# A change to a kernel

A Trainium2 kernel in Tile. Each change is traced through the code before it is run; then its result is given, and at the end why.

## The inputs

From the reference program:

~~~python
kernel_name = 'mk_seq_preln_d2_jaxref_r4_9938b0'
~~~

The reference program's inputs, by name, type and shape:

~~~text
L0_attn_x: float32 [4, 1024, 256]
L0_attn_W_qkv: float32 [256, 768]
L0_attn_W_out: float32 [256, 256]
L0_ffn_gate_w: float32 [256, 8]
L0_ffn_gate_b: float32 [8]
L0_ffn_rw1: float32 [8, 256, 512]
L0_ffn_rb1: float32 [8, 512]
L0_ffn_rw2: float32 [8, 256, 512]
L0_ffn_rb2: float32 [8, 512]
L0_ffn_rw3: float32 [8, 512, 256]
L0_ffn_rb3: float32 [8, 256]
L0_ffn_sw1: float32 [2, 256, 512]
L0_ffn_sb1: float32 [2, 512]
L0_ffn_sw2: float32 [2, 256, 512]
L0_ffn_sb2: float32 [2, 512]
L0_ffn_sw3: float32 [2, 512, 256]
L0_ffn_sb3: float32 [2, 256]
L1_attn_wq: float32 [256, 256]
L1_attn_bq: float32 [256]
L1_attn_wk: float32 [256, 256]
L1_attn_bk: float32 [256]
L1_attn_wv: float32 [256, 256]
L1_attn_bv: float32 [256]
L1_attn_wo: float32 [256, 256]
L1_attn_bo: float32 [256]
L1_attn_gamma: float32 [256]
L1_attn_beta: float32 [256]
L1_ffn_gate_w: float32 [256, 8]
L1_ffn_experts: float32 [8, 256, 256]
~~~

## The kernel

This version passes the check below. Parts that the changes do not touch are left out, as marked.

~~~python
from contextlib import ExitStack
import concourse.bass as bass
import concourse.tile as tile
from concourse import mybir
from concourse._compat import with_exitstack
from concourse.masks import make_identity
F32 = mybir.dt.float32
F32R = mybir.dt.float32r
BF16 = mybir.dt.bfloat16
I32 = mybir.dt.int32
U32 = mybir.dt.uint32
AF = mybir.ActivationFunctionType
ALU = mybir.AluOpType
AX = mybir.AxisListType
PSUM = bass.MemoryType.PSUM
P = 128
D = 256
NB = 4
S = 1024
NT = NB * S // P
UT = 4
UN = UT * P
NU = NT // UT
H = 16
DH = 16
WIN = 64
E = 8
FF = 512
NF = FF // P
CAP = S // E
# ... lines 31 to 67 left out
):
    nc = tc.nc
    mm = nc.tensor.matmul
# ... lines 71 to 80 left out
    def mm_on(*args, **kw):
        return on_tensor(nc.tensor.matmul, *args, **kw)
    def turn_on(*args, **kw):
        return on_tensor(nc.tensor.transpose, *args, **kw)
    const = ctx.enter_context(tc.tile_pool(name="const", bufs=1))
    small = ctx.enter_context(tc.tile_pool(name="small", bufs=3))
    work = ctx.enter_context(tc.tile_pool(name="work", bufs=3))
    banks = ctx.enter_context(ExitStack())
    sets = {}
    def open_banks(**sizes):
        banks.close()
        sets.clear()
        for name, n in sizes.items():
            sets[name] = banks.enter_context(
                tc.tile_pool(name=f"ps_{name}", bufs=n, space=PSUM)
            )
    def open_pairs():
        open_banks(two=3, acc=1, misc=1)
    def two_banks():
        return sets["two"].tile([P, 1024], F32, tag="two", name="two")
# ... lines 101 to 106 left out
        two = two_banks()
# ... lines 108 to 112 left out
    open_banks(one=7, acc=1)
    def one_bank():
        if "one" in sets:
            return lone_bank("one")
        turns.append(0)
        return acc_bank() if len(turns) % 2 else misc_bank()
    turns = []
    x_rows = x_in.rearrange("b s d -> (b s) d")
    out_rows = out.rearrange("b s d -> (b s) d")
    x_t = []
# ... lines 123 to 126 left out
    ident = const.tile([P, P], F32, tag="ident", name="ident")
# ... lines 128 to 137 left out
        base=-DH,
        pattern=[[-32, 4], [0, 32]],
        channel_multiplier=1,
    )
    minus_row = const.tile([P, 1], F32, tag="minus_row", name="minus_row")
    nc.vector.tensor_reduce(minus_row, dsel, AX.X, ALU.max, negate=True)
# ... lines 144 to 150 left out
    first_w.append(first_pool.tile([P, NF, D], F32, name="first2"))
# ... lines 152 to 173 left out
        for kc in range(2):
# ... lines 175 to 180 left out
        for kc in range(2):
# ... lines 182 to 191 left out
        rows = slice(0, 32 * len(tokens))
# ... lines 193 to 195 left out
        rows = slice(0, 32 * n)
# ... lines 197 to 260 left out
    with ExitStack() as lc:
        wpool = lc.enter_context(tc.tile_pool(name="a0_w", bufs=1))
        pool = lc.enter_context(tc.tile_pool(name="a0", bufs=2))
        ST = S // P
        LAG = 2
# ... lines 266 to 270 left out
        with tc.tile_pool(name="a0_raw", bufs=1) as rpool:
# ... lines 272 to 318 left out
        for n, row in enumerate((minus_row, first_row)):
# ... lines 320 to 486 left out
        def weigh(i: int):
# ... lines 488 to 514 left out
            for ab in range(2):
                heads = pt[:, 2 * ab : 2 * ab + 2].rearrange("p r g o c -> p (r g) o c")
                for h in range(2):
                    rows = slice(WIN * h, WIN * h + WIN)
                    for o in range(2):
                        part = heads[rows, :, o]
                        if o == h:
                            nc.gpsimd.affine_select(
                                out=part, in_=part, compare_op=ALU.is_ge, fill=0.0,
                                base=0, pattern=[[0, 8], [1, WIN]], channel_multiplier=-1,
# ... lines 525 to 527 left out
                        else:
                            nc.gpsimd.affine_select(
                                out=part, in_=part, compare_op=ALU.is_ge, fill=0.0,
                                base=-1, pattern=[[0, 8], [-1, WIN]], channel_multiplier=1,
# ... lines 532 to 573 left out
        AHEAD = 3
        EARLY = NT - UT - 4
        job, middle, late = [], [], []
# ... lines 577 to 596 left out
        def end_ffn():
# ... lines 598 to 600 left out
            unit = shared_steps(E, first_w, 0, glu, lambda f: glu[:, f, :])
# ... lines 602 to 623 left out
        for _ in project(0):
# ... lines 625 to 639 left out
        for i in range(NT + LAG + 2):
            last, m = i - LAG, i + AHEAD
# ... lines 642 to 660 left out
            if middle:
                next(middle[0])
                late.append(middle.pop())
            if AHEAD <= m - 1 < NT:
# ... lines 665 to 671 left out
            if 0 <= last < NT:
                sums(last, pts.pop(last), oT_ps)
                oTs[last] = work.tile([P, 512], F32, tag="oT", name="oT0", bufs=2)
                nc.scalar.copy(oTs[last], oT_ps)
        for _ in early_job:
            pass
        in_turn.clear()
        open_pairs()
    def paced(ins, other):
        tc.add_manual_dep(
            ins,
            other.name,
            mybir.DependencyInfo(mybir.DependencyClass.Sync, mybir.DependencyReason.DATA),
            reason="pace",
        )
# ... lines 687 to 696 stand in the diff
    expert_no_i = fpool.tile([P, E], I32, name="expert_no_i")
# ... lines 698 to 720 stand in the diff
    ffn0 = ExitStack()
    with ExitStack() as lc:
        wpool = ffn0.enter_context(tc.tile_pool(name="f0_w", bufs=1))
        spool = ffn0.enter_context(tc.tile_pool(name="f0_s", bufs=1))
        pool = ffn0.enter_context(tc.tile_pool(name="f0", bufs=2))
        f0pool = pool
# ... lines 727 to 743 left out
        for k in range(2):
            t = pool.tile([P, D], F32, tag="yr0", name="sb3_k", bufs=7)
# ... lines 746 to 752 left out
        nc.gpsimd.iota(down_i, pattern=[[-1, E]], base=E, channel_multiplier=0)
# ... lines 754 to 757 left out
        nc.gpsimd.affine_select(
            out=before_m, in_=before_m, compare_op=ALU.is_ge, fill=0.0,
            base=-1, pattern=[[1, P]], channel_multiplier=-1,
# ... lines 761 to 764 left out
        nc.gpsimd.iota(full_i, pattern=[[P, NT]], base=0, channel_multiplier=0)
# ... lines 766 to 780 left out
        def choose():
            def t2(name):
                return small.tile([P, NT, 1], F32, tag=f"{name}_g", name=name)
# ... lines 784 to 814 left out
        def shared(e: int, weights, u: int):
            glu = f0pool.tile([P, NF, UN], F32, tag="glu", name="glu")
            return shared_steps(
                e, weights, u, glu,
                lambda f: f0pool.tile([P, UN], F32, tag="act", name="act", bufs=3),
# ... lines 820 to 841 left out
        for _ in range(2):
            for done in shared(E, first_w, next(first_units)):
                keep(done, 1)
        ps = one_bank()
# ... lines 846 to 869 left out
        tiles = wpool.tile([P, 2, E], F32, name="tiles")
# ... lines 871 to 948 left out
        for job in todo:
# ... lines 950 to 1001 left out
        def up(xbT, ws, nt: int, n: int):
# ... lines 1003 to 1005 left out
            for f0 in range(0, NF, fs):
# ... lines 1007 to 1018 left out
                for ff in range(fs):
                    f = f0 + ff
                    act = pool.tile([P, BT], F32, tag="act", name="act_b", bufs=3)
                    nc.scalar.activation(
# ... lines 1023 to 1025 left out
                        bias=b_blk[0][:, f, n : n + 1],
# ... lines 1027 to 1062 left out
        last = None
        for m, (t0, nt, n) in enumerate(order):
            ws, b3_t, _ = ahead
# ... lines 1066 to 1072 left out
            last = glu, ws[2], b3_t, t0, nt
# ... lines 1074 to 1079 left out
    def wait(n: int):
        for _ in range(n):
            yield 0
    def gate_steps(i0: int, i1: int, bank, lag: int):
        std = small.tile([P, NT], F32, tag="std", name="std")
        nc.scalar.activation(std[:, i0:i1], mv_all[:, i0:i1, 1], AF.Sqrt, bias=eps_t)
        yield from wait(lag)
        nc.vector.reciprocal(rstd_all[:, i0:i1], std[:, i0:i1])
        yield from wait(lag)
# ... lines 1089 to 1101 left out
        yield from wait(2 * lag)
        xTs = []
        for j in range(0, i1 - i0, 2):
            pair = xns[j : j + 2]
            ps = bank()
            for h, xn in enumerate(pair):
                for kc in range(2):
                    c = (2 * h + kc) * P
                    turn_on(ps[:, c : c + P], xn[:, kc * P : (kc + 1) * P], ident)
            xT = gpool.tile([P, 4, P], F32, tag="xTg", name="xTg")
            n = 2 * len(pair)
            nc.scalar.copy(xT[:, :n, :].rearrange("p k t -> p (k t)"), ps[:, : n * P])
            xTs += [xT[:, 2 * h : 2 * h + 2, :] for h in range(len(pair))]
            yield 1
        yield from wait(lag)
        across = gates_across(bank(), gw1, [lambda kc, xT=xT: xT[:, kc, :] for xT in xTs])
        yield 1
        yield from wait(lag)
        nc.vector.tensor_scalar(
            gates[:, i0:i1, :],
            gates_down(bank(), across, i1 - i0),
            CLIP,
            None,
            ALU.max,
# ... lines 1126 to 1213 stand in the diff
        top_v = pool.tile([P, 4, 8], F32, tag="top_v", name="top_v", bufs=1)
        top_i = pool.tile([P, 4, 8], U32, tag="top_i", name="top_i", bufs=1)
        top_f = pool.tile([P, 4, 8], F32, tag="top_f", name="top_f", bufs=1)
        rounds = CAP // 8
        def of_round(k: int):
            return slice(32 * (k // 4), 32 * (k // 4) + 32), k % 4
        last = []
        def behind(do, *args, **kw):
            with ExitStack() as order:
                for ins in last:
                    order.enter_context(tc.issue_after(ins))
                last[:] = [do(*args, **kw).ins]
        for k in range(rounds):
            q, a = of_round(k)
            behind(nc.vector.max, out=top_v[q, a, :], in_=cur[q, a, :])
            yield 0
            if k + 1 < rounds:
                q1, a1 = of_round(k + 1)
                behind(
                    nc.vector.match_replace,
                    out=cur[q1, a1, :], in_to_replace=top_v[q, a, :], in_values=cur[q, a, :],
                    imm_value=-1.0,
                )
                yield 0
            if (k + 1) % (rounds // parts):
                continue
            part = (k + 1) * parts // rounds - 1
            rows = slice(part * P // parts, (part + 1) * P // parts)
            for a in range(4):
                behind(
                    nc.vector.max_index,
                    out=top_i[rows, a, :], in_max=top_v[rows, a, :], in_values=cur[rows, a, :],
                )
# ... lines 1247 to 1253 stand in the diff
                    for h in range(parts):
                        row = 64 * h + 32 * (j % 2) if parts == 2 else 32 * j
# ... lines 1256 to 1271 stand in the diff
            chosen[g, part] = slot_gate, slot_tok, slot_row
            after()
            yield 1
# ... lines 1275 to 1281 stand in the diff
                in_=xn_d[b][:, :],
                in_offset=bass.IndirectOffsetOnAxis(ap=slots[2][:, n : n + 1], axis=0),
            )
            xgs.append(xg)
        newest["rows"] = ga.ins
        return xgs
    def turned(xgs, pool):
        ps = one_bank()
        for h, xg in enumerate(xgs):
            for kc in range(2):
                c = (2 * h + kc) * P
                nc.tensor.transpose(ps[:, c : c + P], xg[:, kc * P : (kc + 1) * P], ident)
# ... lines 1294 to 1301 stand in the diff
                for kc in range(2):
                    mm(
                        ps[:, h * D : (h + 1) * D],
                        lhsT=xgT[:, 2 * h + kc, :],
                        rhs=w_all[:, (2 * m + h) % E, kc, :],
                        start=(kc == 0),
                        stop=(kc == 1),
                    )
            for h in range(2):
                b, e = divmod(2 * m + h, E)
                yg = pool.tile([P, D], F32, tag="yg", name="yg", bufs=4)
                nc.scalar.activation(
# ... lines 1314 to 1327 stand in the diff
            if part:
                order.enter_context(tc.issue_after(newest["ranks"]))
            xgT = turned(xgs, pool)
        ps = two_banks()
        for c in range(2):
            for kc in range(2):
                for h in range(2):
                    half = slice(64 * h, 64 * h + 64)
# ... lines 1336 to 1403 stand in the diff
        apool = lc.enter_context(tc.tile_pool(name="a1_e", bufs=2, side="right"))
        dram = lc.enter_context(tc.tile_pool(name="a1_d", bufs=2, space=bass.MemoryType.DRAM))
        HN = S // H
        HU = UN // HN
        NP = NT
# ... lines 1409 to 1413 left out
        for n, w in enumerate((wq, wk)):
# ... lines 1415 to 1417 left out
            nc.vector.tensor_scalar(
                w_t.rearrange("p k (d c) -> p k d c", c=H),
                w_raw.rearrange("p k (c d) -> p k d c", d=DH),
                1.0 if n else DH**-0.5, None, ALU.mult,
# ... lines 1422 to 1424 left out
        for n, b in enumerate((bq, bk)):
# ... lines 1426 to 1429 left out
        ps = one_bank()
# ... lines 1431 to 1440 left out
        HR = 4 * DH
# ... lines 1442 to 1457 left out
        newest = {}
        def project(u: int):
            xnT = normed[u] = apool.tile([P, 2, UN], F32, tag="xnT", name="xnT_a1", bufs=1)
            for jp in range(UT // 2):
# ... lines 1462 to 1469 left out
                yield from wait(3)
# ... lines 1471 to 1481 left out
            for n, w_t in enumerate(wqk_t):
# ... lines 1483 to 1493 left out
                for g in range(2):
                    bias = b_col[:, 2 * n + g : 2 * n + g + 1]
# ... lines 1496 to 1535 left out
        def load(p: int):
            u, i = divmod(p, UT)
            q_st, k_st = q_ring[p % RING].bitcast(F32), k_ring[p % RING].bitcast(F32)
            for hh in range(2):
# ... lines 1540 to 1542 left out
                for m in range(2):
                    row = HR * hh + 2 * DH * m
# ... lines 1545 to 1549 left out
        def maxima(p: int, j: int, kk: int, tops):
            q_st, k_st = q_ring[p % RING], k_ring[p % RING]
            if "one" in sets and kk:
                whole, sc = [], bank_pair()
            else:
                two = two_banks().rearrange("p (h c) -> p h c", h=2)
                whole, sc = [two], [two[:, 0], two[:, 1]]
            for hh in range(2):
                rows = slice(HR * hh, HR * hh + HR)
# ... lines 1559 to 1565 left out
            if whole:
                last = nc.vector.tensor_reduce(tops[:, :, j, kk], whole[0], AX.X, ALU.max)
            else:
                for hh in range(2):
                    last = nc.vector.tensor_reduce(
# ... lines 1571 to 1595 left out
        def scores(p: int, k: int, rp: int):
            q_st, k_st = q_ring[p % RING], k_ring[p % RING]
            sc = bank_pair()
            cols = slice(rp * 512, (rp + 1) * 512)
            for top in range(2):
                for hh in range(2):
                    rows = slice(HR * hh, HR * hh + HR)
# ... lines 1603 to 1667 left out
        def finish(i0: int, ys):
            n = len(ys)
            lag = 2 if i0 + n < NT else 0
            mv = small.tile([P, 4, 2], F32, tag="mv1", name="mv1")
            for j in range(n):
                st = small.tile([P, 6], F32, tag="st", name="st")
# ... lines 1674 to 1676 left out
            yield from wait(lag)
            std = small.tile([P, 4], F32, tag="std1", name="std1")
            nc.scalar.activation(std[:, :n], mv[:, :n, 1], AF.Sqrt, bias=eps_t)
            yield from wait(lag)
            rstd = small.tile([P, 4], F32, tag="rstd1", name="rstd1")
            nc.vector.reciprocal(rstd[:, :n], std[:, :n])
            yield from wait(lag)
            for j in range(n):
                x = x_t[i0 + j]
                v = nc.gpsimd if lag else nc.vector
                v.tensor_scalar(
                    ys[j], ys[j], mv[:, j, 0:1], rstd[:, j : j + 1], ALU.subtract, ALU.mult
                )
                v.tensor_tensor(ys[j], ys[j], gamma_b, ALU.mult)
                v.tensor_tensor(ys[j], ys[j], beta_b, ALU.add)
                v.tensor_tensor(x, x, ys[j], ALU.add)
                yield from wait(lag)
            yield from wait(2 * lag)
            for j in range(n):
                note(i0 + j)
# ... lines 1697 to 1733 stand in the diff
        def step(jobs) -> int:
            while jobs:
                did = next(jobs[0], None)
                if did is not None:
                    return did
                jobs.pop(0)
            return 0
        def some(idle: bool):
            with ExitStack() as behind:
                for ins in newest.values():
                    behind.enter_context(tc.issue_after(ins))
                step(between)
                step(aside)
                if step(outs) or step(projects) or step(gating) or idle:
                    step(sort)
        def all_of(jobs):
            while jobs:
                step(jobs)
        top_parts, noted = {}, []
        def maxima_step(m: int, kk: int):
            p, j = divmod(m, KT)
            if p >= NP:
                return
            if j == 0 and kk == 0:
                top_parts[p] = small.tile([P, 2, KT, 2], F32, tag="tops", name="tops")
            maxima(p, j, kk, top_parts[p])
            if j == KT - 1 and kk == 1:
                if "one" in sets:
                    noted.append(p)
                else:
                    max_rows(p, top_parts.pop(p))
# ... lines 1765 to 1771 stand in the diff
                in_=ys_d[:, :],
                in_offset=bass.IndirectOffsetOnAxis(ap=slots[k][:, i : i + 1], axis=0),
            )
            if behind is not None:
                paced(ga.ins, behind)
            landing.append((i, k, yr))
        def take(lag: int):
            while len(landing) > lag:
                i, k, yr = landing.pop(0)
                nc.vector.scalar_tensor_tensor(
                    x_t[i], yr, weight[k][:, i, :], x_t[i], ALU.mult, ALU.add
# ... lines 1783 to 1789 left out
        def fetches():
            note_some()
            yield 0
            for i, k in to_fetch:
                fetch(i, k, newest["scalar"])
                yield from wait(2)
                take(2)
                note_some()
            yield from wait(4)
# ... lines 1799 to 1834 left out
        for _ in beside:
            pass
        ffn0.close()
        gpool = fc.enter_context(tc.tile_pool(name="f1", bufs=2))
# ... lines 1839 to 1849 left out
        for _ in values(0):
# ... lines 1851 to 1855 left out
        aside.append(fetches())
        before, oT_ps = None, None
        open_banks(one=5, two=1, acc=1)
        in_turn.append("all")
        for s in range(NP * KT + 1):
            p, k = divmod(s, KT)
            if k == 0:
# ... lines 1863 to 1866 left out
                if p + 3 < NP:
                    load(p + 3)
                if p % UT == 3 and p + 5 < NP:
# ... lines 1870 to 1875 left out
            noted.clear()
            for half in range(2 if p < NP else 0):
                pts.append(scores(p, k, half))
                maxima_step(s + AHEAD, half)
            for half in range(2 if s else 0):
                sums(*divmod(s - 1, KT), half, before, oT_ps)
# ... lines 1882 to 1888 stand in the diff
                nc.scalar.copy(
                    oT.rearrange("p g h n -> p h g n"),
                    oT_ps.rearrange("p (h g n) -> p h g n", h=2, g=4),
                )
                outs.append(put_out(p - 1, oT))
        in_turn.clear()
        open_pairs()
        all_of(outs)
        while between or gating or sort or aside:
            for jobs in (between, gating, sort, aside):
                step(jobs)
    with ExitStack() as lc:
        wpool = lc.enter_context(tc.tile_pool(name="f2_w", bufs=1))
        pool = lc.enter_context(tc.tile_pool(name="f2", bufs=2))
        w_all = wide[:, :4].rearrange("p u k t -> p (u k t)").rearrange(
            "p (e k f) -> p e k f", e=E, k=2
        )
        nc.sync.dma_start(out=w_all, in_=experts.rearrange("e (k p) f -> p e k f", p=P))
        place_i = wide[:, 4].rearrange("p k t -> p (k t)").bitcast(I32)
        paced(
            nc.gpsimd.iota(place_i, pattern=[[1, S]], base=0, channel_multiplier=0).ins, last_xn[0]
# ... lines 1910 to 2017 stand in the diff
    "L0_ffn_rw1", "L0_ffn_rb1", "L0_ffn_rw2", "L0_ffn_rb2", "L0_ffn_rw3", "L0_ffn_rb3",
    "L0_ffn_sw1", "L0_ffn_sb1", "L0_ffn_sw2", "L0_ffn_sb2", "L0_ffn_sw3", "L0_ffn_sb3",
    "L1_attn_wq", "L1_attn_bq", "L1_attn_wk", "L1_attn_bk", "L1_attn_wv", "L1_attn_bv",
    "L1_attn_wo", "L1_attn_bo", "L1_attn_gamma", "L1_attn_beta",
    "L1_ffn_gate_w", "L1_ffn_experts",
]
_OUTS = [((NB, S, D), "float32")]
def kernel(**inputs):
# ... lines 2026 to 2028 left out
    from concourse import mybir as _mybir
    from concourse.bass_utils import run_bass_kernel_spmd as _run
    nc = _bacc.Bacc("TRN2", target_bir_lowering=False, num_devices=1)
    arrays, args = {}, []
    for name in _INS:
        a = _np.ascontiguousarray(inputs[name])
        arrays[f"in_{name}_dram"] = a
        args.append(nc.dram_tensor(f"in_{name}_dram", a.shape, _mybir.dt.from_np(a.dtype), kind="ExternalInput").ap())
    for i, (shape, dtype) in enumerate(_OUTS):
        dt = _mybir.dt.from_np(_np.dtype(dtype))
        args.append(nc.dram_tensor(f"out_{i}_dram", shape, dt, kind="ExternalOutput").ap())
# ... lines 2040 to 2044 left out
~~~

## The check

Each version is built for the chip and then run in the instruction-level simulator with its race detector on. The run must end, and the outputs must be finite and agree with the reference within bounds. A version can fail by a data race, a semaphore race, a deadlock, NaN or inf, wrong values, a read of memory that it has not written, or a refusal by the build. The simulator fills memory that was never written with NaN and refuses most reads of bytes that still belong to an earlier tile. Tile gives a tile its slot at its first write; tiles of one tag take their slots in the order in which the code first writes them, while other ready work may be reordered; a deadlock over slots is found when the kernel is built.

## Change 1, to the kernel above

~~~diff
--- before.py
+++ after.py
@@ -687,10 +687,8 @@
     fc = ctx.enter_context(ExitStack())
     fpool = fc.enter_context(tc.tile_pool(name="f1_w", bufs=1))
     fdram = fc.enter_context(tc.tile_pool(name="f1_d", bufs=1, space=bass.MemoryType.DRAM))
-    GB = 2
-    GE = GB * E
     TB = S // P
-    GT = GB * TB
+    SEQS = (range(NB - 1), range(NB - 1, NB))
     gw1 = fpool.tile([P, 2, 32], F32, name="gw1")
     nc.vector.memset(gw1, 0.0)
     nc.sync.dma_start(out=gw1[:, :, :E], in_=gate1_w.rearrange("(k p) e -> p k e", p=P))
@@ -698,23 +696,14 @@
     nc.gpsimd.iota(expert_no_i, pattern=[[1, E]], base=0, channel_multiplier=0)
     expert_no = fpool.tile([P, 1, E], F32, name="expert_no")
     nc.vector.tensor_copy(expert_no[:, 0, :], expert_no_i)
-    first_slot = fpool.tile([P, 1, E], F32, name="first_slot")
-    nc.vector.tensor_scalar(first_slot, expert_no, float(CAP), -1.0, ALU.mult, ALU.add)
-    place1_i = fpool.tile([P, 1], I32, name="place1_i")
-    nc.gpsimd.iota(place1_i, pattern=[[0, 1]], base=1, channel_multiplier=1)
-    place1 = fpool.tile([P, 1], F32, name="place1")
-    nc.vector.tensor_copy(place1, place1_i)
     gates = fpool.tile([P, NT, E], F32, name="gates")
     xn_d = [fdram.tile([S, D], F32, name=f"xn_d{b}") for b in range(NB)]
-    y_d = [fdram.tile([E * CAP + 1, D], F32, name=f"y_d{b}") for b in range(NB)]
-    rank_d = [fdram.tile([S * E, 1], F32, name=f"rank_d{b}") for b in range(GB)]
-    none = fpool.tile([P, S * E // P], F32, name="none")
+    y_d = [fdram.tile([(1 + CAP) * E, D], F32, name=f"y_d{b}") for b in range(NB)]
+    none = fpool.tile([4, D // 4], F32, name="none")
     nc.gpsimd.memset(none, 0.0)
-    for b in range(GB):
-        nc.gpsimd.dma_start(out=rank_d[b].rearrange("(p n) o -> p (n o)", p=P), in_=none)
     for b in range(NB):
         nc.gpsimd.dma_start(
-            out=y_d[b][E * CAP :, :].rearrange("o (p n) -> (o p) n", p=4), in_=none[:4, :]
+            out=y_d[b][E - 1 : E, :].rearrange("o (p n) -> (o p) n", p=4), in_=none
         )
     ones1 = fpool.tile([P, P], F32, name="ones1")
     nc.gpsimd.memset(ones1, 1.0)
@@ -1126,88 +1115,48 @@
         )
         yield 1
     def share_steps(g: int, bank, lag: int):
-        mine = gates[:, g * GT : (g + 1) * GT, :]
-        by_seq = mine.rearrange("p (b t) e -> p b t e", b=GB)
+        n = len(SEQS[g])
+        mine = gates[:, SEQS[g][0] * TB : (SEQS[g][-1] + 1) * TB, :]
+        by_seq = mine.rearrange("p (b t) e -> p b t e", b=n)
         for _ in range(8):
-            part = small.tile([P, GB, E], F32, tag="part", name="part")
+            part = gpool.tile([P, n, E], F32, tag=f"part{g}", name="part")
             nc.vector.tensor_reduce(part, by_seq.rearrange("p b t e -> p b e t"), AX.X, ALU.add)
             for _ in range(lag):
                 yield 0
             ps = bank()
             mm_on(
-                ps[:, :GE], lhsT=ones1, rhs=part.rearrange("p b e -> p (b e)"),
+                ps[:, : n * E], lhsT=ones1, rhs=part.rearrange("p b e -> p (b e)"),
                 start=True, stop=True,
             )
-            rc = small.tile([P, GB, 1, E], F32, tag="rc", name="rc")
-            nc.vector.reciprocal(rc[:, :, 0, :], ps[:, :GE].rearrange("p (b e) -> p b e", b=GB))
-            nc.vector.tensor_tensor(by_seq, by_seq, rc.to_broadcast([P, GB, TB, E]), ALU.mult)
-            rsum = small.tile([P, GT, 1], F32, tag="rsum", name="rsum")
+            rc = gpool.tile([P, n, 1, E], F32, tag=f"rc{g}", name="rc")
+            nc.vector.reciprocal(
+                rc[:, :, 0, :], ps[:, : n * E].rearrange("p (b e) -> p b e", b=n)
+            )
+            nc.vector.tensor_tensor(by_seq, by_seq, rc.to_broadcast([P, n, TB, E]), ALU.mult)
+            rsum = gpool.tile([P, n * TB, 1], F32, tag=f"rsum{g}", name="rsum")
             nc.vector.tensor_reduce(rsum[:, :, 0], mine, AX.X, ALU.add)
             nc.vector.reciprocal(rsum, rsum)
-            nc.vector.tensor_tensor(mine, mine, rsum.to_broadcast([P, GT, E]), ALU.mult)
+            nc.vector.tensor_tensor(
+                mine, mine, rsum.to_broadcast([P, n * TB, E]), ALU.mult
+            )
             yield 1
-    def choose_steps(g: int, bank, chosen, after):
-        by_tile = gpool.tile([P, TB, GE], F32, tag="by_tile", name="by_tile", bufs=1)
-        nc.vector.tensor_copy(
-            by_tile.rearrange("p t (b e) -> p t b e", b=GB),
-            gates[:, g * GT : (g + 1) * GT, :].rearrange("p (b t) e -> p t b e", b=GB),
-        )
-        yield 0
-        cur = gpool.tile([GE, S], F32, tag="cur", name="cur")
-        for hf in range(2):
-            ps = bank()
-            for t in range(TB // 2):
-                turn_on(
-                    ps[:GE, t * P : (t + 1) * P], by_tile[:, hf * TB // 2 + t, :], ident
-                )
-            nc.vector.tensor_copy(cur[:, hf * 512 : (hf + 1) * 512], ps[:GE, :])
-            yield 1
-        top_v = gpool.tile([GE, CAP], F32, tag="top_v", name="top_v", bufs=1)
-        top_i = gpool.tile([GE, CAP], U32, tag="top_i", name="top_i", bufs=1)
-        for k in range(CAP // 8):
-            eight = slice(8 * k, 8 * k + 8)
-            nc.vector.max(out=top_v[:, eight], in_=cur)
-            yield 0
-            nc.vector.max_index(out=top_i[:, eight], in_max=top_v[:, eight], in_values=cur)
-            yield 0
-            if k < CAP // 8 - 1:
-                nxt = gpool.tile([GE, S], F32, tag="cur", name="cur")
-                nc.vector.match_replace(
-                    out=nxt, in_to_replace=top_v[:, eight], in_values=cur, imm_value=-1.0
-                )
-                cur = nxt
-                yield 0
-        top_f = gpool.tile([GE, CAP], F32, tag="top_f", name="top_f", bufs=1)
-        nc.vector.tensor_copy(top_f, top_i)
-        ps = bank()
-        turn_on(ps[:, :GE], top_v, ident[:GE, :GE])
-        turn_on(ps[:, GE : 2 * GE], top_f, ident[:GE, :GE])
-        slot_gate = gpool.tile([P, GE], F32, tag="slot_gate", name="slot_gate", bufs=1)
-        nc.vector.tensor_copy(slot_gate, ps[:, :GE])
-        slot_tok = gpool.tile([P, GE], F32, tag="slot_tok", name="slot_tok", bufs=1)
-        nc.vector.tensor_copy(slot_tok, ps[:, GE : 2 * GE])
-        slot_row = gpool.tile([P, GE], I32, tag="slot_row", name="slot_row", bufs=1)
-        nc.vector.tensor_copy(slot_row, slot_tok)
-        chosen[g] = slot_gate, slot_tok, slot_row
-        after()
-        yield 1
     last_xn = []
-    def choose_halves(g: int, bank, chosen, after, pool, parts: int = 2):
-        by_tile = pool.tile([P, TB, 2, GE], F32, tag="by_tile", name="by_tile", bufs=1)
-        for n in range(2):
+    def choose_parts(g: int, bank, after, parts: int):
+        pool, seqs = gpool, SEQS[g]
+        nr = len(seqs) * E
+        by_tile = pool.tile([P, TB, 32], F32, tag="by_tile", name="by_tile", bufs=1)
+        for n in range(32 // E):
+            b = seqs[n % len(seqs)]
             nc.vector.tensor_copy(
-                by_tile[:, :, n].rearrange("p t (b e) -> p t b e", b=GB),
-                gates[:, g * GT : (g + 1) * GT, :].rearrange("p (b t) e -> p t b e", b=GB),
+                by_tile[:, :, n * E : (n + 1) * E], gates[:, b * TB : (b + 1) * TB, :]
             )
         yield 0
         cur = pool.tile([P, 4, S], F32, tag="cur", name="cur", bufs=1)
         for hf in range(2):
             ps = bank()
             for t in range(TB // 2):
-                nc.tensor.transpose(
-                    ps[:32, t * P : (t + 1) * P],
-                    by_tile[:, hf * TB // 2 + t].rearrange("p n e -> p (n e)"),
-                    ident,
+                turn_on(
+                    ps[:32, t * P : (t + 1) * P], by_tile[:, hf * TB // 2 + t], ident
                 )
             nc.vector.tensor_copy(cur[:32, 0, hf * 512 : (hf + 1) * 512], ps[:32, :])
             yield 1
@@ -1247,7 +1196,7 @@
                 yield 0
             behind(nc.vector.tensor_copy, top_f[rows], top_i[rows])
             ps = bank()
-            n = GE // parts
+            n = nr // parts
             for k0, top in enumerate((top_v, top_f)):
                 for j in range(part * 4 // parts, (part + 1) * 4 // parts):
                     q = slice(32 * j, 32 * j + 32)
@@ -1256,16 +1205,16 @@
                         with ExitStack() as order:
                             if part:
                                 order.enter_context(tc.issue_after(newest["ranks"]))
-                            mm(
+                            mm_on(
                                 ps[row : row + 32, k0 * n : (k0 + 1) * n],
                                 lhsT=top[q].rearrange("p a i -> p (a i)"),
-                                rhs=ident[q, 32 * j + h : 32 * j + GE : parts],
+                                rhs=ident[q, 32 * j + h : 32 * j + nr : parts],
                                 start=True,
                                 stop=True,
                             )
-            slot_gate = pool.tile([P, n], F32, tag=f"slot_gate{part}", name="slot_gate", bufs=1)
-            slot_tok = pool.tile([P, n], F32, tag=f"slot_tok{part}", name="slot_tok", bufs=1)
-            slot_row = pool.tile([P, n], I32, tag=f"slot_row{part}", name="slot_row", bufs=1)
+            slot_gate = pool.tile([P, n], F32, name=f"slot_gate{g}{part}", bufs=1)
+            slot_tok = pool.tile([P, n], F32, name=f"slot_tok{g}{part}", bufs=1)
+            slot_row = pool.tile([P, n], I32, name=f"slot_row{g}{part}", bufs=1)
             nc.vector.tensor_copy(slot_tok, ps[:, n : 2 * n])
             nc.vector.tensor_copy(slot_row, slot_tok)
             nc.scalar.copy(slot_gate, ps[:, :n])
@@ -1275,7 +1224,7 @@
     def take_rows(slots, columns, pool):
         xgs = []
         for b, n in columns:
-            xg = pool.tile([P, D], F32, tag="xg", name="xg", bufs=16)
+            xg = pool.tile([P, D], F32, tag="xg", name="xg", bufs=24)
             ga = nc.gpsimd.indirect_dma_start(
                 out=xg[:, :],
                 out_offset=None,
@@ -1294,8 +1243,10 @@
         xgT = pool.tile([P, 4, P], F32, tag="xgT", name="xgT", bufs=3)
         nc.scalar.copy(xgT.rearrange("p k t -> p (k t)"), ps)
         return xgT
+    def slots_of(b: int, e: int, first: int, n: int):
+        return y_d[b].rearrange("(r e) d -> e r d", e=E)[e, 1 + first : 1 + first + n, :]
     def experts_on(g: int, xgs, pool, w_all):
-        slot_gate = chosen[g][0]
+        slot_gate = chosen[g, 0][0]
         def product(m: int, xgT):
             ps = two_banks()
             for h in range(2):
@@ -1314,14 +1265,15 @@
                     yg, ps[:, h * D : (h + 1) * D], AF.Copy,
                     scale=slot_gate[:, 2 * m + h : 2 * m + h + 1],
                 )
-                nc.sync.dma_start(out=y_d[g * GB + b][e * CAP : (e + 1) * CAP, :], in_=yg)
-        last = None
-        for m in range(GE // 2 + 1):
-            if m < GE // 2:
+                nc.sync.dma_start(out=slots_of(SEQS[g][b], e, 0, CAP), in_=yg)
+        n, last = len(xgs) // 2, None
+        for m in range(n + 1):
+            if m < n:
                 xgT = turned(xgs[2 * m : 2 * m + 2], pool)
             if m:
                 product(m - 1, last)
             last = xgT
+            yield m
     def half_experts(g: int, part: int, m: int, xgs, pool, w_all):
         slot_gate = chosen[g, part][0]
         with ExitStack() as order:
@@ -1336,68 +1288,32 @@
                     mm(
                         ps[half, c * D : (c + 1) * D],
                         lhsT=xgT[:, 2 * c + kc, half],
-                        rhs=w_all[:, (2 * (m + c) + h) % E, kc, :],
+                        rhs=w_all[:, 2 * (m + c) + h, kc, :],
                         start=(kc == 0),
                         stop=(kc == 1),
                     )
         for c in range(2):
-            b = (m + c) // (E // 2)
             yg = pool.tile([P, D], F32, tag="yg", name="yg", bufs=4)
             nc.scalar.activation(
                 yg, ps[:, c * D : (c + 1) * D], AF.Copy, scale=slot_gate[:, m + c : m + c + 1]
             )
             for h in range(2):
-                row = ((2 * (m + c) + h) % E) * CAP + 64 * part
                 newest["outputs"] = nc.sync.dma_start(
-                    out=y_d[g * GB + b][row : row + 64, :], in_=yg[64 * h : 64 * h + 64, :]
+                    out=slots_of(SEQS[g][0], 2 * (m + c) + h, 64 * part, 64),
+                    in_=yg[64 * h : 64 * h + 64, :],
                 ).ins
-    def sources(rank, n: int):
-        def t3(name, e=E):
-            return gpool.tile([P, GT, e], F32, tag=name, name=name, bufs=2)[:, :n]
-        key = t3("key")
-        nc.vector.tensor_scalar(key, rank, float(E), None, ALU.mult)
-        nc.vector.tensor_tensor(key, key, expert_no.to_broadcast([P, n, E]), ALU.add)
-        best = t3("best", 1)
-        nc.vector.tensor_reduce(best[:, :, 0], key, AX.X, ALU.max)
-        nc.vector.tensor_tensor(key, key, best.to_broadcast([P, n, E]), ALU.is_equal)
-        nc.vector.tensor_tensor(rank, rank, first_slot.to_broadcast([P, n, E]), ALU.add)
-        nc.vector.tensor_tensor(key, key, rank, ALU.mult)
-        taken = t3("taken", 1)[:, :, 0]
-        nc.vector.tensor_scalar(taken, best[:, :, 0], E - 0.5, None, ALU.is_gt)
-        src_f = t3("src_f", 1)[:, :, 0]
-        nc.vector.tensor_reduce(src_f, key, AX.X, ALU.add)
-        nc.vector.scalar_tensor_tensor(
-            src_f, src_f, -float(E * CAP), taken, ALU.add, ALU.mult
-        )
-        nc.vector.tensor_scalar(src_f, src_f, float(E * CAP), None, ALU.add)
-        src_row = gpool.tile([P, GT], I32, tag="src_row", name="src_row", bufs=2)[:, :n]
-        newest["numbers"] = nc.vector.tensor_copy(src_row, src_f).ins
-        return src_row
-    taken = []
-    def back(b: int, t: int, src_row, n: int, adder, rows):
+    def back(b: int, t: int, src_row):
         i = b * TB + t
-        yr = rows.tile([P, D], F32, tag=f"yr{b // GB}", name="yr", bufs=16)
         nc.gpsimd.indirect_dma_start(
-            out=yr[:, :],
+            out=x_t[i][:, :],
             out_offset=None,
             in_=y_d[b][:, :],
-            in_offset=bass.IndirectOffsetOnAxis(ap=src_row[:, n : n + 1], axis=0),
-        )
-        adder.tensor_tensor(yr, yr, x_t[i], ALU.add)
-        taken.append((i, yr))
-    def put_taken():
-        with tc.issue_after(newest["outputs"]):
-            for i, yr in taken:
-                nc.sync.dma_start(out=out_rows[i * P : (i + 1) * P, :], in_=yr)
-        taken.clear()
-    def read_ranks():
-        rank = gpool.tile([P, GT, E], F32, tag="rank", name="rank", bufs=1)
-        for b in range(GB):
-            nc.sync.dma_start(
-                out=rank[:, b * TB : (b + 1) * TB, :],
-                in_=rank_d[b].rearrange("(t p e) o -> p t (e o)", p=P, e=E),
-            )
-        return rank
+            in_offset=bass.IndirectOffsetOnAxis(ap=src_row[:, t : t + 1], axis=0),
+            compute_op=ALU.add,
+        )
+    def put(b: int):
+        for i in range(b * TB, (b + 1) * TB):
+            nc.sync.dma_start(out=out_rows[i * P : (i + 1) * P, :], in_=x_t[i])
     chosen = {}
     with ExitStack() as lc:
         wpool = lc.enter_context(tc.tile_pool(name="a1_w", bufs=1, side="right"))
@@ -1697,37 +1613,14 @@
                 yield 0
             yield from wait(lag)
             gating.append(gate_steps(i0, i0 + n, misc_bank, 2 if lag else 0))
-            if i0 + n == GT:
+            if i0 + n == len(SEQS[0]) * TB:
                 gating.append(share_steps(0, misc_bank, 2))
                 gating.append(then(lambda: sort.append(
-                    choose_steps(0, misc_bank, chosen, chose)
+                    choose_parts(0, misc_bank, lambda: None, 1)
                 )))
         def then(f):
             f()
             yield 0
-        def chose():
-            aside.append(ranks())
-        def ranks():
-            slot_tok = chosen[0][1]
-            at = gpool.tile([P, GB, E], F32, tag="at", name="at", bufs=1)
-            nc.vector.scalar_tensor_tensor(
-                at, slot_tok.rearrange("p (b e) -> p b e", b=GB), float(E),
-                expert_no.to_broadcast([P, GB, E]), ALU.mult, ALU.add,
-            )
-            at_i = gpool.tile([P, GE], I32, tag="at_i", name="at_i", bufs=1)
-            nc.vector.tensor_copy(at_i, at.rearrange("p b e -> p (b e)"))
-            yield 0
-            for n in range(GE):
-                sc = nc.gpsimd.indirect_dma_start(
-                    out=rank_d[n // E][:, :],
-                    out_offset=bass.IndirectOffsetOnAxis(ap=at_i[:, n : n + 1], axis=0),
-                    in_=place1[:, :],
-                    in_offset=None,
-                )
-                tc.declare_no_dep(sc.ins, group="to_ranks", reason="places differ")
-                tc.add_to_no_dep_group("to_ranks", sc.ins)
-                paced(sc.ins, newest["scalar"])
-                yield from wait(2)
         AHEAD = 12
         KT = 8
         outs, projects, between, gating, sort, aside = [], [], [], [], [], []
@@ -1765,7 +1658,9 @@
         pools = {"yr": f0pool}
         landing, whole = [], []
         def fetch(i: int, k: int, behind=None):
-            yr = pools["yr"].tile([P, D], F32, tag="yr0", name="yr0", bufs=7)
+            yr = pools["yr"].tile(
+                [P, D], F32, tag="yr0", name="yr0", bufs=7 if pools["yr"] is f0pool else 4
+            )
             ga = nc.gpsimd.indirect_dma_start(
                 out=yr[:, :],
                 out_offset=None,
@@ -1882,7 +1777,7 @@
             for n in due:
                 max_rows(n, top_parts.pop(n))
             for half in range(2):
-                some(half == 0 and k % 4 == 0)
+                some(half == 0 or s + AHEAD >= NP * KT)
             before = pts
             if k == 0 and s:
                 oT = work.tile([P, 4, 2, HN], F32, tag="oT", name="oT1", bufs=2)
@@ -1910,108 +1805,145 @@
         )
         place = wide[:, 5].rearrange("p k t -> p (k t)")
         nc.gpsimd.tensor_copy(place, place_i)
-        slot_col = wpool.tile([P, 2, E // 2, E], BF16, name="slot_col")
-        nc.gpsimd.memset(slot_col, 0.0)
+        whole_col = wpool.tile([P, E, E], BF16, name="whole_col")
+        half_col = wpool.tile([P, 2, E // 2, E], BF16, name="half_col")
+        nc.gpsimd.memset(whole_col, 0.0)
+        nc.gpsimd.memset(half_col, 0.0)
+        slot_i = wpool.tile([P, E], I32, name="slot_i")
+        nc.gpsimd.iota(slot_i, pattern=[[0, E]], base=1, channel_multiplier=1)
+        nc.gpsimd.tensor_scalar(
+            whole_col.rearrange("p n e -> p (n e)")[:, :: E + 1], slot_i, 0.5, None, ALU.mult
+        )
         for h in range(2):
-            slot_i = wpool.tile([P, 2, E // 2], I32, name=f"slot_i{h}")
+            half_i = wpool.tile([P, 2, E // 2], I32, name=f"half_i{h}")
             nc.gpsimd.iota(
-                slot_i, pattern=[[64, 2], [0, E // 2]], base=1 - 64 * h, channel_multiplier=1
+                half_i, pattern=[[64, 2], [0, E // 2]], base=1 - 64 * h, channel_multiplier=1
             )
             half = slice(64 * h, 64 * h + 64)
             for part in range(2):
                 nc.gpsimd.tensor_scalar(
-                    slot_col.rearrange("p n m e -> p n (m e)")[half, part, h :: E + 2],
-                    slot_i[half, part, :], 0.5 + 0.5 * part, None, ALU.mult,
-                )
-        RB = 32 * (GB - 1) + E
-        sums_to = wpool.tile([RB, 1 + S], F32, name="sums_to")
-        nc.gpsimd.memset(sums_to, 0.0)
-        nc.gpsimd.memset(sums_to[:, 0:1], -0.5 * (64 * 65 // 2))
-        def run(job):
-            for _ in job:
-                pass
-        columns = [(n // E, n) for n in range(GE)]
-        xgs0 = take_rows(chosen[0], columns, pool)
-        run(share_steps(1, one_bank, 0))
+                    half_col.rearrange("p n m e -> p n (m e)")[half, part, h :: E + 2],
+                    half_i[half, part, :], 0.5, None, ALU.mult,
+                )
+        times_e = []
+        for n, by in enumerate((E, -E)):
+            unit = wpool.tile([P, P], F32, name=f"times_e{n}")
+            nc.gpsimd.tensor_scalar(unit, ident, float(by), None, ALU.mult)
+            times_e.append(unit)
+        first_sum = -0.5 * (CAP * (CAP + 1) // 2)
+        n0 = len(SEQS[0])
+        sums_to = wpool.tile([32 * (n0 - 1) + E, 1 + S], F32, name="sums_to")
+        nc.gpsimd.memset(sums_to[:, 0:1], first_sum)
+        last_sums = wpool.tile([E, 1 + S], F32, name="last_sums")
+        nc.gpsimd.memset(last_sums[:, 0:1], first_sum)
+        def half_less(g: int, part: int):
+            tok = chosen[g, part][1]
+            less = wpool.tile([P, tok.shape[1]], F32, name=f"half_less{g}{part}")
+            nc.vector.tensor_scalar(less, tok, -1.0, 0.5, ALU.mult, ALU.add)
+            return less
+        def signs(ps, less, n: int, col, start: bool, stop: bool):
+            hot = pool.tile([P, S], BF16, tag="hot", name="hot", bufs=3)
+            nc.scalar.activation(hot, place, AF.Sign, bias=less[:, n : n + 1])
+            for hf in range(2):
+                newest["ranks"] = mm(
+                    ps[:, hf * 512 : (hf + 1) * 512],
+                    lhsT=col,
+                    rhs=hot[:, hf * 512 : (hf + 1) * 512],
+                    start=start,
+                    stop=stop,
+                ).ins
+        def sources(rows, mine):
+            ps = one_bank()
+            for t in range(TB):
+                key = ps[:, t * E : (t + 1) * E]
+                mm(key, lhsT=ones1[:1], rhs=expert_no[:1, 0], start=True, stop=False)
+                for n, unit in enumerate(times_e):
+                    mm(
+                        key,
+                        lhsT=rows[:, t * P + 1 - n : (t + 1) * P + 1 - n],
+                        rhs=unit[mine, mine],
+                        start=False,
+                        stop=(n == 1),
+                    )
+            src_row = gpool.tile([P, TB], I32, tag="src_row", name="src_row")
+            nc.vector.tensor_reduce(
+                src_row, ps[:, : TB * E].rearrange("p (t e) -> p t e", t=TB), AX.X, ALU.max
+            )
+            return src_row
+        less0 = half_less(0, 0)
+        xgs0 = take_rows(chosen[0, 0], [(n // E, n) for n in range(n0 * E)], pool)
+        rank0 = two_banks()
+        expert_jobs = experts_on(0, xgs0, pool, w_all)
+        def sign_jobs():
+            for n in range(n0 * E):
+                b, e = divmod(n, E)
+                mine = slice(32 * b, 32 * b + E)
+                signs(rank0[mine], less0, n, whole_col[:, e, :], e == 0, e == E - 1)
+                if e == E - 1:
+                    nc.scalar.copy(sums_to[mine, 1:], rank0[mine, :])
+                yield n
+        def rank_jobs(b: int):
+            mine = slice(32 * b, 32 * b + E)
+            return sources(sums_to[mine], mine)
+        def backs(b: int, src_row):
+            for t in range(TB):
+                back(b, t, src_row)
+        sign_job = sign_jobs()
+        for n, _ in enumerate(share_steps(1, one_bank, 0)):
+            if n:
+                next(expert_jobs)
+            if n > 1:
+                next(sign_job)
         ready = []
-        choose = choose_halves(1, one_bank, chosen, lambda: ready.append(0), wpool)
+        choose = choose_parts(1, one_bank, lambda: ready.append(0), 2)
         for _ in range(4):
             next(choose)
-        experts_on(0, xgs0, pool, w_all)
-        for _ in range(8):
+        next_b = 0
+        for n, _ in enumerate(expert_jobs):
             next(choose)
-        src_row = sources(read_ranks(), GT)
-        rest = iter([(b, t) for b in range(GB) for t in range(TB)])
-        def some_back(n: int):
-            with tc.issue_after(newest["rows"]):
-                for _ in range(n):
-                    b, t = next(rest)
-                    back(b, t, src_row, b * TB + t, nc.gpsimd, pool)
-        columns = [(GB + m // (E // 2), m) for m in range(E)]
-        rank_ps = two_banks()
-        def ranks_of(part: int, m: int):
-            tok = chosen[1, part][1][:, m : m + 1]
-            hot = pool.tile([P, S], BF16, tag="hot", name="hot", bufs=3)
-            if part:
-                newest["hot"] = nc.vector.tensor_scalar(hot, place, tok, None, ALU.is_equal).ins
-            else:
-                nc.scalar.activation(hot, place, AF.Sign, bias=half_less[:, m : m + 1])
-            b, mb = divmod(m, E // 2)
-            for hf in range(2):
-                newest["ranks"] = mm(
-                    rank_ps[32 * b : 32 * b + E, hf * 512 : (hf + 1) * 512],
-                    lhsT=slot_col[:, part, mb, :],
-                    rhs=hot[:, hf * 512 : (hf + 1) * 512],
-                    start=(mb == 0),
-                    stop=(mb == E // 2 - 1),
-                ).ins
-        some_back(7)
-        while not ready:
+            for _ in range(3):
+                if next(sign_job, None) == (next_b + 1) * E + 1:
+                    backs(next_b, rank_jobs(next_b))
+                    next_b += 1
+        while next_b == 0 or not ready:
             next(choose)
-        half_less = wpool.tile([P, E], F32, name="half_less")
-        nc.vector.tensor_scalar(half_less, chosen[1, 0][1], -1.0, 0.5, ALU.mult, ALU.add)
+            if next(sign_job, None) == (next_b + 1) * E + 1:
+                backs(next_b, rank_jobs(next_b))
+                next_b += 1
+        put(0)
+        for _ in sign_job:
+            pass
+        columns = [(NB - 1, m) for m in range(E // 2)]
+        rank1 = two_banks()[:E]
+        def last_signs(part: int, m: int, less):
+            signs(
+                rank1, less, m, half_col[:, part, m, :],
+                part == m == 0, part == 1 and m == E // 2 - 1,
+            )
+        less = half_less(1, 0)
         xgs = take_rows(chosen[1, 0], columns, pool)
-        for m in range(0, E, 2):
+        for b in range(next_b, n0):
+            backs(b, rank_jobs(b))
+        for m in range(0, E // 2, 2):
             half_experts(1, 0, m, xgs[m : m + 2], pool, w_all)
             for c in range(2):
-                ranks_of(0, m + c)
+                last_signs(0, m + c, less)
             next(choose)
-        for b in range(GB):
-            nc.scalar.copy(sums_to[32 * b : 32 * b + E, 1:], rank_ps[32 * b : 32 * b + E, :])
-        put_taken()
-        some_back(7)
-        run(choose)
+        for b in range(1, n0):
+            with tc.issue_after(newest["outputs"]):
+                put(b)
+        for _ in choose:
+            pass
+        less = half_less(1, 1)
         xgs = take_rows(chosen[1, 1], columns, pool)
-        some_back(2)
-        src_rows = []
-        for b in range(GB):
-            for m in range(b * E // 2, (b + 1) * E // 2, 2):
-                for c in range(2):
-                    ranks_of(1, m + c)
-                half_experts(1, 1, m, xgs[m : m + 2], pool, w_all)
-            mine = slice(32 * b, 32 * b + E)
-            if b == 0:
-                rank_half = wpool.tile([RB, S], F32, name="rank_half")
-                with tc.issue_after(newest["hot"]):
-                    nc.vector.tensor_tensor(
-                        rank_half, sums_to[:, 1:], sums_to[:, :S], ALU.subtract
-                    )
-            rankT = pool.tile([P, S], F32, tag="rankT", name="rankT")
-            nc.vector.tensor_tensor(rankT[mine], rank_ps[mine, :], rank_half[mine], ALU.add)
-            ps = one_bank()
-            for t in range(TB):
-                nc.tensor.transpose(
-                    ps[:, t * E : (t + 1) * E], rankT[mine, t * P : (t + 1) * P],
-                    ident[mine, mine],
-                )
-            rank = gpool.tile([P, TB, E], F32, tag="rank1", name="rank1")
-            nc.scalar.copy(rank.rearrange("p n e -> p (n e)"), ps[:, : TB * E])
-            src_rows.append(sources(rank, TB))
-        with tc.issue_after(newest["numbers"]):
-            for b in range(GB):
-                for t in range(TB):
-                    back(GB + b, t, src_rows[b], t, nc.vector, pool)
-        put_taken()
+        for m in range(E // 2):
+            last_signs(1, m, less)
+        nc.scalar.copy(last_sums[:, 1:], rank1)
+        for m in range(0, E // 2, 2):
+            half_experts(1, 1, m, xgs[m : m + 2], pool, w_all)
+        src_row = sources(last_sums, slice(0, E))
+        backs(NB - 1, src_row)
+        put(NB - 1)
 _INS = [
     "L0_attn_x", "L0_attn_W_qkv", "L0_attn_W_out",
     "L0_ffn_gate_w", "L0_ffn_gate_b",
~~~

### Trace

1. Hunks in order.
- H1: groups become `SEQS = (range(3), range(3,4))`.
- H2: `y_d` becomes [1032,256]; `rank_d`, `first_slot`, `place1` go; `none` is [4,64]; the zero row is row 7.
- H3: `share_steps` uses `gpool` tags per group; `choose_steps` goes; `choose_parts` fills `by_tile` [P,8,32].
- H4–5: `n = nr // parts`, `mm_on`, slot tiles named per group.
- H6: `xg` bufs 24.
- H7–9: `slots_of`; `experts_on` becomes a generator; `back` accumulates by DMA into `x_t`; `put`.
- H10: group 0 is triggered at tile 24; `ranks` goes.
- H11: `yr0` bufs 4 outside `f0pool`.
- H12: `sort` is stepped more often.
- H13: new tail with `whole_col`, `half_col`, `times_e`, `sums_to`, `rank0`, `rank1`, `sources`.

2. H1–2. `none` is 4×64 = 256 values, one row of D. In `(r e)` layout row 7 is r=0, e=7. An unchosen token has rank 0 everywhere, key = e, maximum 7, which is the zeroed row. Rows 0–6 are never written; is one gathered? The maximum is at least 7, so no. The removed scatters take with them only their `paced` edges and no-dep group.

3. `share_steps`. g=0: `ps[:, :24]`, `rsum` [P,24,1]. g=1: `gates[:, 24:32]`, 8 columns. `gpool` exists from the `f1` line, before either generator runs.

4. `choose_parts`, parts=1. `by_tile` columns take sequences 0,1,2,0, so all 32 are written. Round k uses quadrant k//4, slot k%4; k=15 alone passes the `continue`, `rows` = 0:128. For j=0..3, `row = 32*j`, `lhsT` is [32,32], `rhs=ident[q, 32j:32j+24]`, output `ps[32j:32j+32, 24*k0:24*k0+24]`. Partition 32j+8a+i is rank order 0..127.

Question: four row tiles write one bank; do they collide? The Trainium skill, "PSUM — Partial Sum Buffer", measures the collision for row tiles on one bank × quadrant. Here j fixes both the row tile and the quadrant, and k0=0,1 on a quadrant share a row tile. The quadrants are disjoint. The `parts == 1` branch of `row` is printed code that had no caller before; the body of `on_tensor` is left out.

For parts=2, nr=8, n=4: `ident[q, 32j+h : 32j+8 : 2]` gives 4 columns, experts h, h+2, h+4, h+6. This matches `2*(m+c)+h` ≤ 7 in `half_experts`.

5. `slots_of` and experts. Expert e, slot s lands on row (1+s)·8+e, at most 128·8+7 = 1031 < 1032. `b, e = divmod(2m+h, 8)` for m=0..11 gives b=0..2. `xg`: 24 slots hold xgs0; the next 4 wait for `turned` m=0,1, which depend on nothing later.

6. Rank arithmetic. `hot[p,c] = Sign(c − tok + 0.5)`. With weight w = 0.5(p+1), the sum at c=−1 is −0.5·8256 = `first_sum`. The difference at c = tok is 2w = p+1. Weights up to 64 in steps of 0.5 need at most 8 significant bits and are exact in bf16. The diagonal `[:, ::9]` of 64 gives 8 elements, matching `slot_i` [P,8]. For `half_col`, both parts now use Sign, so 0.5 for both fits; ranks 1..64 and 65..128 sum to 8256. `sources` forms e + 8·(rows[c+1] − rows[c]) = 8·rank+e, the `slots_of` row. All values are below 2^24.

7. Reads of `sums_to` without the full memset. Shape [72,1025]. Column 0 is set on all rows; columns 1: are copied for rows 0:8, 32:40, 64:72. `sources` reads only `sums_to[mine]`. `last_sums[:,1:]` is copied before its `sources`.

8. Generator counts. The share loop yields 8 times: `expert_jobs` takes 7 (m=0..6), `sign_job` 6 (n=0..5). The remaining 6 expert trips give 18 sign steps, n=6..23. n=9 triggers b=0 (copy at n=7), n=17 triggers b=1 (copy at n=15). b=2 runs in `range(2,3)` after the copy at n=23. `choose` has had 4+6 steps; part 0 needs 1+2+16+4 yields, so the `while` continues to `ready`. Two more steps follow, well short of exhaustion.

9. Accumulation bits. `rank0[mine]` uses quadrants 0,1,2, and each half is its own bank, so groups do not clear each other. `rank1` starts at part 0, m=0 and stops at part 1, m=3; its tile holds its slot throughout. In `sources`, group t completes before group t+1 starts; the start clears bits, not data.

10. Row tiles in `sources`. `mm(key, lhsT=ones1[:1], ...)` reads partition 0, row tile 0. For b=1 the next two matmuls read `lhsT=sums_to[32:40]`, `rhs=unit[32:40, 32:40]`: row tile 32. For b=2 it is row tile 64. All write `ps[0:128, 8t:8t+8]`, the same bank, quadrants and bytes, 8 fp32 columns.

Question: does anything separate them? The Trainium skill, "TensorE: Matmul & The Clock Gate", states that matmuls on distinct row groups run concurrently, a few ns apart. The PSUM page states that such writes into one bank × quadrant raise the collision error at 4 or more columns. Tile gives two TensorE instructions queue order only, which does not cover row tiles. These calls use plain `mm`, with no `paced` edge. At t=0 the row-32 matmul may wait for the scalar copy. At t=1 the row-0 matmul follows the row-32 one with no wait at all. For b=0 and the last group, all operands start at partition 0 and nothing collides. The conflict first arises at `rank_jobs(1)`, on n=17.

11. `two` slots (3). `rank0` holds one until the copy at n=23, products rotate in the other two, `rank1` is first written after. With `rank1` live, `half_experts` has two slots. No cycle forms.

12. `back` and `put`. Accumulate is issued from GpSimd, the legal queue. It reads and writes `x_t[i]`, once per tile, each partition once. Tile tracks the `y_d` writes, the `x_t` accumulate and the `put` read. `put(0)` follows `backs(0)` because the `while` demands `next_b > 0`.

13. Space. `gpool` gains `cur` at 16384 bytes against the old 8192, and opens during attention; `yr0` drops 3 KiB and several tags go. The total cannot be formed from the printed lines. `src_row` as an I32 output of a max reduce holds exact integers; on whether the builder accepts it the Trainium skill does not say.

14. Weighing. Indices, counts, initialisation and slots close. A build refusal for space or the integer reduce is possible but not shown by printed lines. The unordered row-tile writes in `sources` for b=1 and b=2 are present on every schedule. The forecast is a PSUM bank conflict, reported as a data race at `rank_jobs(1)`.

Verdict before the run: it fails with a data race (chance of passing: 27 in 100).

### Result

The version failed with a data race.

~~~text
PsumBankConflict: PSUM bank conflict (core 0): PE WRITE(acc_23902) and the earlier PE WRITE(acc_23902) both use PSUM bank 6, partitions 0-31, and nothing orders them: the earlier instruction is PE instruction #12010 and engine PE is only synchronized with PE instructions through #12003. PSUM collision: two Tensor Engine matmuls from different row tiles (stationary operands at SBUF partitions 32 and 0, tiling mode 32x128) write the same PSUM bank quadrant (partitions 0-127 and 0-127) without ordering. The PE array runs different row tiles of one tiling mode concurrently; on trn2 this is NRT error 1004 (PSUM_COLLISION) at 4 or more fp32 columns per matmul and silently wrong sums at 1-2 columns.
Prior Instruction I-23905 :  PE Matmult out=[dt.float32@acc_23902_set:[[512, 128], [1, 8]]] in=[dt.float32@times_e1_23371_set+4128:[[128, 8], [1, 8]], dt.float32@sums_to_23373_set+32800:[[1025, 8], [1, 128]]] start_tensor_calc=False stop_tensor_calc=True tile_size=(32, 128) tile_position=(32, 0) 
Current Instruction I-23906 :  PE Matmult out=[dt.float32@acc_23902_set+8:[[512, 128], [1, 8]]] in=[dt.float32@expert_no_6888_set:[[8, 1], [1, 8]], dt.float32@ones1_6905_set:[[128, 1], [1, 128]]] start_tensor_calc=True stop_tensor_calc=False tile_size=(32, 128) tile_position=(0, 0) 
~~~

## Trying a fix

Step 10 found it. The prior instruction reads `sums_to` +32800 = 32·1025, partition 32, closing t=0 of `rank_jobs(1)`; the current one reads `ones1` at partition 0, opening t=1 at +8. A repair must keep each call of `sources` on one row tile, so that queue order suffices.

~~~diff
--- before.py
+++ after.py
@@ -1857,5 +1857,6 @@
             for t in range(TB):
                 key = ps[:, t * E : (t + 1) * E]
-                mm(key, lhsT=ones1[:1], rhs=expert_no[:1, 0], start=True, stop=False)
+                one = slice(mine.start, mine.start + 1)
+                mm(key, lhsT=ones1[one], rhs=expert_no[one, 0], start=True, stop=False)
                 for n, unit in enumerate(times_e):
                     mm(
~~~

`ones1` and `expert_no` hold the same row on every partition, so the values stay. All three matmuls of a group now start at partition 32b and share a row tile, for every b; the last call stays at 0. Shapes, counts and space are unchanged. The build already accepted the integer reduce. What remains open is a fault after `rank_jobs(1)`, such as in the accumulating gathers or the last sequence, that the stop hid. Chance of passing: 85 in 100.

The patched version passed the check.

The run confirms that the conflict is gone for b=1 and b=2 and that it hid no later fault that the check finds; the patched version was not run on a chip. The patch cures the fault: each call of `sources` keeps its 24 matmuls on one row tile. It adds no wait and gives up no part of the change. The try says that a repair must keep each call on one row tile, which is too strict: a wait between matmuls of different row tiles would order their writes too.

## Why change 1 failed

The rule stands in the message and in the Trainium skill, "PSUM — Partial Sum Buffer": two row tiles of one tiling mode must not write one bank × quadrant unordered, and at 4 or more fp32 columns trn2 raises error 1004. A chip would be harmed too (not run).

Before the change `sources` issued no matmul. The ranks of the first two sequences were read back from `rank_d`; those of the last two came from transposes whose operands, `rankT[mine, ...]` and `ident[mine, mine]`, started at one partition for each bank.

The trace in hindsight. Step 10 decided it and holds: it names the reported pair, the row-0 matmul of t=1 behind the row-32 matmul at `rank_jobs(1)`. The pair inside t=0, which step 10 also suspected, is not the one reported; the message does not show why.

The first run reached the simulator, which settles step 13's doubts on space and the I32 reduce for the build. It did not reach the b=2 case at row tile 64; the patched version did, and passed. That version still zeroes only row 7 of `y_d`, so its pass agrees with step 2 that rows 0–6 are never gathered on the inputs checked. Step 4 rested partly on the left-out `on_tensor`, and step 13's `yr0` saving on left-out lines; the patched version keeps step 4's matmuls, which clears them in the simulator only.

To carry over. When matmuls with few contraction rows write the same PSUM bank and quadrants, list the start partition of each one's operands for every value of the loop index. A seed matmul fixed at partition 0 beside operands sliced at 32·b puts two row tiles on one bank for every b above 0, and queue order alone does not order them; a wait, an explicit drain or a common row tile cures that.
